# A change to a kernel

A Trainium2 kernel in raw Bass. Each change is traced through the code before it is run; then its result is given, and at the end why.

## The inputs

From the reference program:

~~~python
kernel_name = 'mk_decoder_postln_d2_seqx_r8_0c5b99'
~~~

The reference program's inputs, by name, type and shape:

~~~text
x: float32 [32, 64, 128]
ctx_1024: float32 [32, 64, 128]
L0_attn_Wq: float32 [128, 128]
L0_attn_Wk: float32 [128, 128]
L0_attn_Wv: float32 [128, 128]
L0_attn_Wo: float32 [128, 128]
L0_xattn_Wq: float32 [128, 128]
L0_xattn_Wk: float32 [128, 128]
L0_xattn_Wv: float32 [128, 128]
L0_xattn_Wp: float32 [128, 128]
L0_xattn_bp: float32 [128]
L0_xattn_ln_g: float32 [8]
L0_xattn_ln_b: float32 [8]
L0_ffn_w_gate: float32 [352, 128]
L0_ffn_w_up: float32 [352, 128]
L0_ffn_w_down: float32 [128, 352]
L1_attn_cpe1_w: float32 [128, 1, 3]
L1_attn_cpe1_b: float32 [128]
L1_attn_norm1_g: float32 [128]
L1_attn_norm1_b: float32 [128]
L1_attn_in_w: float32 [128, 128]
L1_attn_in_b: float32 [128]
L1_attn_actp_w: float32 [128, 128]
L1_attn_actp_b: float32 [128]
L1_attn_dwc_w: float32 [128, 1, 3]
L1_attn_dwc_b: float32 [128]
L1_attn_qk_w: float32 [128, 256]
L1_attn_qk_b: float32 [256]
L1_attn_lepe_w: float32 [128, 1, 3]
L1_attn_lepe_b: float32 [128]
L1_attn_out_w: float32 [128, 128]
L1_attn_out_b: float32 [128]
L1_attn_cpe2_w: float32 [128, 1, 3]
L1_attn_cpe2_b: float32 [128]
L1_attn_norm2_g: float32 [128]
L1_attn_norm2_b: float32 [128]
L1_attn_fc1_w: float32 [128, 512]
L1_attn_fc1_b: float32 [512]
L1_attn_fc2_w: float32 [512, 128]
L1_attn_fc2_b: float32 [128]
L1_xattn_Wq: float32 [128, 128]
L1_xattn_bq: float32 [128]
L1_xattn_Wk: float32 [128, 128]
L1_xattn_bk: float32 [128]
L1_xattn_Wv: float32 [128, 128]
L1_xattn_bv: float32 [128]
L1_xattn_Wo: float32 [128, 128]
L1_xattn_bo: float32 [128]
L1_ffn_W_router: float32 [128, 8]
L1_ffn_W_gate: float32 [8, 128, 256]
L1_ffn_b_gate: float32 [8, 256]
L1_ffn_W_up: float32 [8, 128, 256]
L1_ffn_b_up: float32 [8, 256]
L1_ffn_W_out: float32 [8, 256, 128]
L1_ffn_b_out: float32 [8, 128]
~~~

## The kernel

This version passes the check below. Parts that the changes do not touch are left out, as marked.

~~~python
from contextlib import ExitStack
import numpy as np
import concourse.bass as bass
from concourse import mybir
F32 = mybir.dt.float32
BF16 = mybir.dt.bfloat16
I32 = mybir.dt.int32
U32 = mybir.dt.uint32
ALU = mybir.AluOpType
ACT = mybir.ActivationFunctionType
AX = mybir.AxisListType.X
B, S, D = 32, 64, 128
H, DK = 16, 8
P = 128
TILES = 2
TOK = TILES * P
SEQ = TOK // S
XBANK = -(-SEQ * 128 // 512)
CHUNKS = B * S // TOK
GROUPS, GH = 4, 4
PAIRS = H // 2
EPS = 1e-5
FFN, FFN_PAD, BLOCK = 352, 384, 16
KC = FFN_PAD // P
HID = 512
EXPERTS, EM = 8, 256
ABOVE_TIE = float(np.float32(1.0 - 2.0 ** -23))
MAGIC = 1.5 * 2.0 ** 22
COLS = ["x_ln_g", "x_ln_b", "cpe1_b", "n1_g", "n1_b", "in_b", "actp_b", "dwc_b", "q_b", "k_b", "lepe_b",
        "out_b", "cpe2_b", "n2_g", "n2_b", "fc2_b", "bq", "bk", "bv",
        "cpe1_w0", "cpe1_w1", "cpe1_w2", "dwc_w0", "dwc_w1", "dwc_w2", "lepe_w0", "lepe_w1", "lepe_w2",
        "cpe2_w0", "cpe2_w1", "cpe2_w2"]
COL = {n: k for k, n in enumerate(COLS)}
MATS = ["a0_q", "a0_qs", "a0_k", "a0_ks", "a0_v", "a0_o", "a1_q", "a1_k", "a1_v", "a1_o",
        "in", "actp", "q", "k", "out", "a2_q", "a2_k", "a2_v", "a2_o"]
MAT = {n: k for k, n in enumerate(MATS)}
TABLES = [("ident", P), ("rope", P), ("diag", P), ("cos_q", S), ("sin_q", S), ("cos_k", S), ("sin_k", S),
          ("head", H), ("member", GH), ("iota", EXPERTS)]
TAB, _w = {}, 0
for _n, _c in TABLES:
    TAB[_n] = (_w, _w + _c)
    _w += _c
TABLE_W = _w
WINDOW = 12
def spans_of(numbers):
    spans = []
    for n in sorted(numbers):
        if spans and spans[-1].stop == n:
            spans[-1] = range(spans[-1].start, n + 1)
        else:
            spans.append(range(n, n + 1))
    return spans
def tile_phases(parts, last):
    return [0.3 + sum(w for k, w in enumerate(parts) if 0 <= u - k < TILES) for u in range(TILES + last)]
Q = TILES / 4
ATTENTION_TILES = tile_phases([2.6, 0.9, 2.1, 0.3, 0.5], 5)
PHASES = {
# ... lines 58 to 61 left out
    "linear": [w * Q for w in (2.0, 3.0, 1.5, 5.0, 3.5, 2.5, 4.0, 2.0, 2.0, 4.0, 3.0, 1.5, 2.0, 3.5, 2.5, 4.0)],
    "experts": [1.0 * Q, 3.5, 3.5] + [2.6 * Q] * (2 * EXPERTS) + [3.0 * Q],
    "weights": [4.0, 1.0, 4.0],
}
FRONT = PHASES["a0"] + PHASES["a1"] + PHASES["ffn"]
BACK = PHASES["linear"] + PHASES["a2"] + PHASES["experts"]
def weave(front, back):
    at = []
    for half, costs in ((0, front), (1, back)):
        done = 0.0
        for c in costs:
            at.append(((done + c / 2) / sum(costs), half))
            done += c
    return [half for _, half in sorted(at)]
def run(front, back, order):
    halves = (front, back)
    for half in order:
        next(halves[half])
    for h in halves:
        assert next(h, "done") == "done", "a phase is left"
def nothing():
    return
    yield
class Half:
    pass
def decoder(nc, x_in, ctx_in, mats_in, cols_in, fp4_gu_in, fp4_d_in, fc1_in, fc1b_in, fc2_in, bp_in, bo_in,
            router_in, wg_in, wu_in, eb_in, wo_in, bout_in, tables_in, cmask_in, identb_in, out):
    with ExitStack() as ctx:
        def sb(name, shape, dt=F32):
            return ctx.enter_context(nc.sbuf_tensor(name, shape, dt))
        def sem(name):
            return ctx.enter_context(nc.semaphore(name))
        cleared = []
        def signal(name):
            s = sem(name)
            cleared.append(s)
            return s
        mats = sb("mats", [P, len(MATS), P])
        cols = sb("cols", [P, len(COLS)])
        tabs = sb("tabs", [P, TABLE_W])
        cmask = sb("cmask", [P, S], BF16)
        identb = sb("identb", [P, P], BF16)
        fp4_gu = sb("fp4_gu", [P, 2 * KC, P])
        fp4_d = sb("fp4_d", [P, FFN_PAD])
        gu_w = sb("gu_w", [P, 2 * FFN_PAD])
        d_w = sb("d_w", [P, KC, P])
        fc1 = sb("fc1", [P, HID])
        fc1b = sb("fc1b", [P, HID // P])
        fc2 = sb("fc2", [P, HID // P, P])
        bp = sb("bp", [P, P])
        bo = sb("bo", [P, P])
        router = sb("router", [P, EXPERTS])
        wg = sb("wg", [P, EXPERTS, EM])
        wu = sb("wu", [P, EXPERTS, EM])
        eb = sb("eb", [P, 2, EXPERTS * 2])
        wo = sb("wo", [P, EXPERTS * 2, P])
        bout = sb("bout", [EXPERTS, P])
        cw1 = sb("cw1", [P, 2])
        minus_half = sb("minus_half", [P, TILES])
        eps = sb("eps", [P, TILES])
        xin = sb("xin", [P, TILES, P])
        cin = sb("cin", [P, TILES, P])
        xout = sb("xout", [P, TILES, P])
        def half(name, bank):
            h = Half()
            h.bank = bank
            h.x = sb(name + "x", [P, TILES, P])
            h.xT = sb(name + "xT", [P, TOK])
            h.cT = sb(name + "cT", [P, TOK])
            h.resid = sb(name + "resid", [P, TILES, P])
            h.qT = sb(name + "qT", [P, TOK])
            h.kT = sb(name + "kT", [P, TOK])
            h.q4 = sb(name + "q4", [P, GROUPS, TOK])
            h.k4 = sb(name + "k4", [P, SEQ, GH, S])
            h.v2_all = sb(name + "v2", [P, SEQ * H + WINDOW - 2, DK + 1])
            h.v2 = h.v2_all[:, 0:SEQ * H, :].rearrange("p (b h) e -> p b h e", h=H)
            h.probs = sb(name + "probs", [P, 2, H, S])
            h.pT = sb(name + "pT", [P, 2, PAIRS, P])
            h.row_max = sb(name + "row_max", [P, 2, H])
            h.rden = sb(name + "rden", [P, 2, H])
            h.heads = sb(name + "heads", [P, 2, P])
            h.headsT = sb(name + "headsT", [P, 2, P])
            h.r = sb(name + "r", [P, 2, P])
            h.st = sb(name + "st", [P, 2, 6])
            h.mv = sb(name + "mv", [P, 2, 2])
            h.rs = sb(name + "rs", [P, 2])
            h.xt_turned = signal(name + "xt_turned")
            h.xt_here = signal(name + "xt_here")
            h.summed = signal(name + "summed")
            h.stat = signal(name + "stat")
            h.mean_here = signal(name + "mean_here")
            h.eps_added = signal(name + "eps_added")
            h.rstd_here = signal(name + "rstd_here")
            h.x_new = signal(name + "x_new")
            h.resid_here = signal(name + "resid_here")
            h.q_proj = signal(name + "q_proj")
            h.k_proj = signal(name + "k_proj")
            h.v_proj = signal(name + "v_proj")
            h.q_here = signal(name + "q_here")
            h.k_here = signal(name + "k_here")
            h.q4_here = signal(name + "q4_here")
            h.k4_here = signal(name + "k4_here")
            h.v2_here = signal(name + "v2_here")
            h.scores = signal(name + "scores")
            h.max_here = signal(name + "max_here")
            h.shifted = signal(name + "shifted")
            h.exped = signal(name + "exped")
            h.p_turned = signal(name + "p_turned")
            h.pT_here = signal(name + "pT_here")
            h.mixed = signal(name + "mixed")
            h.den_here = signal(name + "den_here")
            h.heads_here = signal(name + "heads_here")
            h.heads_turned = signal(name + "heads_turned")
            h.headsT_here = signal(name + "headsT_here")
            h.projected = signal(name + "projected")
            return h
        F, K = half("f_", 0), half("b_", 4)
        t_cos = sb("t_cos", [P, TOK])
        t_sin = sb("t_sin", [P, TOK])
        qk = sb("qk", [P, 2, TILES * H, DK])
        qk2 = sb("qk2", [P, 2, TILES * H, DK])
        qks = sb("qks", [P, 2 * TILES * H])
        qkv = sb("qkv", [P, 2 * TILES * H])
        qky = sb("qky", [P, 2 * TILES * H])
        qkt = sb("qkt", [P, 2 * TILES * H])
        QW = 2 * KC * P
        qmax = sb("qmax", [P, QW // BLOCK])
        qrcp = sb("qrcp", [P, QW // BLOCK])
        qv = sb("qv", [P, QW])
        qe = sb("qe", [P, QW])
        xq = sb("xq", [P, TILES, P])
        sg = sb("sg", [P, 2, FFN])
        hq = sb("hq", [P, 2, FFN_PAD])
        hT = sb("hT", [P, 2, FFN_PAD])
        a0 = sb("a0", [P, TOK])
        a1 = sb("a1", [P, TOK])
        nt = sb("nt", [P, TILES, P])
        nst = sb("nst", [P, TILES, 6])
        nmv = sb("nmv", [P, TILES, 2])
        nrs = sb("nrs", [P, TILES])
        xn = sb("xn", [P, TOK])
        act_res = sb("act_res", [P, TOK])
        y0 = sb("y0", [P, TOK])
        y1 = sb("y1", [P, TOK])
        xi = sb("xi", [P, TOK])
        e_q = sb("e_q", [P, TOK])
        e_k = sb("e_k", [P, TOK])
        l_q = sb("l_q", [P, TOK])
        l_k = sb("l_k", [P, TOK])
        q_rope = sb("q_rope", [P, TOK])
        k_rope = sb("k_rope", [P, TILES, P])
        vz = sb("vz", [P, TILES, 2, P])
        kvd = sb("kvd", [P, SEQ, P])
        ksum = sb("ksum", [P, SEQ])
        kmd = sb("kmd", [P, SEQ, H])
        zden = sb("zden", [P, TILES * H])
        att = sb("att", [P, TILES, P])
        lep = sb("lep", [P, TOK])
        gel = sb("gel", [P, HID // P, TOK])
        lg = sb("lg", [P, TILES, EXPERTS])
        top = sb("top", [P, TILES, 8])
        topi = sb("topi", [P, TILES, 8], U32)
        topf = sb("topf", [P, TILES, 2])
        small = sb("small", [P, TILES, 4])
        ew = sb("ew", [P, TILES, EXPERTS])
        ew2 = sb("ew2", [P, TILES, EXPERTS])
        ewT = sb("ewT", [EXPERTS, TOK])
        esg = sb("esg", [P, 2, TOK])
        ehid = sb("ehid", [P, 2, 2, TOK])
        acc = sb("acc", [P, TILES, P])
        ps = ctx.enter_context(nc.psum_tensor("ps", [P, 8, 512], F32))
        def col(name):
            return cols[:, COL[name]:COL[name] + 1]
        def mat(name):
            return mats[:, MAT[name], :]
        def tab(name):
            a, b = TAB[name]
            return tabs[:, a:b]
        def seqs(t):
            return t.rearrange("p (b n) -> p b n", n=S)
        def tile(t):
            return slice(P * t, P * t + P)
        ident = tab("ident")
        mats_here = sem("mats_here")
        tabs_here = sem("tabs_here")
        fp4_here = sem("fp4_here")
        biases_here = sem("biases_here")
        late_here = sem("late_here")
# ... lines 250 to 327 left out
        ENGINES = ("pe", "act", "dve", "pool")
        through = {e: signal("through_" + e) for e in ENGINES}
        opened = {e: sem("opened_" + e) for e in ENGINES}
        spans = spans_of([s.num for s in cleared])
        BOTH = weave(FRONT, BACK)
        FIRST = weave(FRONT, PHASES["weights"])
        LAST = weave([], BACK)
        block = ctx.enter_context(nc.Block())
        @block.sync
        def _(sp):
            def tiles(dram, c):
                return dram.rearrange("(c t p) d -> c p t d", t=TILES, p=P)[c]
            def prefetch(c):
                sp.wait_ge(ct_turned, 1)
                sp.sem_clear(c_here)
                sp.dma_start(cin[:, :, :], tiles(ctx_in, c)).then_inc(c_here, 16)
                sp.wait_ge(F.summed, TILES)
                sp.sem_clear(x_here)
                sp.dma_start(xin[:, :, :], tiles(x_in, c)).then_inc(x_here, 16)
            def close_segment():
                for t in through.values():
                    sp.wait_ge(t, 1)
                for span in spans:
                    sp.sem_clear(span)
            def open_segment():
                for t in opened.values():
                    sp.sem_inc(t, 1)
# ... lines 355 to 361 left out
            open_segment()
            sp.dma_start(fp4_gu[:, :, :], fp4_gu_in).then_inc(fp4_here, 16)
            sp.dma_start(fp4_d[:, :], fp4_d_in).then_inc(fp4_here, 16)
            sp.dma_start(bp[:, :], bp_in.partition_broadcast(P)).then_inc(biases_here, 16)
            sp.dma_start(bo[:, :], bo_in.partition_broadcast(P)).then_inc(biases_here, 16)
# ... lines 367 to 369 left out
            for dst, src in late:
                sp.dma_start(dst, src).then_inc(late_here, 16)
            sp.wait_ge(late_here, 16 * len(late))
            sp.wait_ge(xout_free, 16)
            prefetch(1)
# ... lines 375 to 390 left out
        def _(pe):
            def turn_x(h, sub, src, bank):
                for t in range(TILES):
                    if sub:
                        pe.wait_ge(h.x_new, (sub - 1) * TILES + t + 1)
                    ins = pe.transpose(ps[:, bank, tile(t)], src[:, t, :], ident)
                ins.then_inc(h.xt_turned, 1)
            def values(h, src, w, bank):
                for b in range(SEQ):
                    for half in range(2):
                        ins = pe.matmul(ps[S * half:S * half + S, bank + b // 4, tile(b % 4)],
                                        src[:, S * b:S * b + S], mat(w), start=True, stop=True)
                ins.then_inc(h.v_proj, 1)
            def attention_tiles(h, n, sub, causal, w_out):
                B0 = h.bank
                base = n * TILES
                def turn_probs(t, part):
                    pe.wait_ge(h.exped, base + t + 1)
                    if n or t or part:
                        pe.wait_ge(h.pT_here, 2 * (base + t) + part)
                    for j in range(4):
                        ins = pe.transpose(ps[:, B0 + 2, tile(j)],
                                           h.probs[:, t % 2, 8 * part + 2 * j:8 * part + 2 * j + 2, :]
                                           .rearrange("p h k -> p (h k)"), ident)
                    ins.then_inc(h.p_turned, 1)
# ... lines 416 to 429 left out
                for u in range(TILES + 5):
# ... lines 431 to 455 left out
                    if 0 <= u - 2 < TILES:
# ... lines 457 to 462 left out
                        for j in range(PAIRS):
                            for b in range(2):
                                v0 = (2 * t + b) * H + 2 * j
                                ins = pe.matmul(ps[S * b:S * b + S, B0 + 3, 18 * j:18 * j + WINDOW * (DK + 1)],
                                                h.pT[:, t % 2, j, S * b:S * b + S],
                                                h.v2_all[:, v0:v0 + WINDOW, :].rearrange("p h e -> p (h e)"),
                                                start=True, stop=True, skip_group_check=True)
                        ins.then_inc(h.mixed, 1)
                    yield
            def self_attention():
# ... lines 473 to 476 left out
                ins.then_inc(ct_turned, 1)
                turn_x(F, 0, xin, 3)
                yield
                pe.wait_ge(mats_here, 16)
                pe.wait_ge(F.xt_here, 1)
                pe.wait_ge(ct_here, 1)
                pe.matmul(ps[:, 0, 0:TOK], mat("a0_q"), F.xT[:, :], start=True, stop=True)
                pe.matmul(ps[:, 1, 0:TOK], mat("a0_qs"), F.xT[:, :], start=True, stop=True).then_inc(F.q_proj, 1)
                yield
                pe.matmul(ps[:, 2, 0:TOK], mat("a0_k"), F.xT[:, :], start=True, stop=True)
                pe.matmul(ps[:, 3, 0:TOK], mat("a0_ks"), F.xT[:, :], start=True, stop=True).then_inc(F.k_proj, 1)
                yield
                pe.wait_ge(F.q_here, 1)
                values(F, F.xT, "a0_v", 0)
                pe.wait_ge(F.k_here, 1)
                yield
                pe.wait_ge(zeros_set, 1)
                yield from attention_tiles(F, 0, 0, True, "a0_o")
            def cross_attention():
                turn_x(F, 1, F.x, 3)
                yield
                pe.wait_ge(F.xt_here, 2)
                for j, (src, w, sig) in enumerate(((F.xT, "a1_q", F.q_proj), (F.cT, "a1_k", F.k_proj))):
                    for t in range(TILES):
                        ins = pe.matmul(ps[:, j, tile(t)], src[:, tile(t)], mat(w), start=True, stop=True)
                    ins.then_inc(sig, 1)
                values(F, F.cT, "a1_v", 2)
                yield
                yield
                yield
                yield
                pe.wait_ge(hln, 20)
                for j in range(2):
                    for t in range(TILES):
                        ins = pe.transpose(ps[:, j, tile(t)], qk[:, j, H * t:H * t + H, :].rearrange("p h d -> p (h d)"),
                                           ident)
                ins.then_inc(qk_turned, 1)
                yield
                yield from attention_tiles(F, 1, 1, False, "a1_o")
# ... lines 516 to 550 left out
            def ffn_weights():
                yield
                pe.wait_ge(fp4_w_ready, 1)
                for c in range(2 * KC):
                    pe.transpose(ps[:, 4 + c // 4, tile(c % 4)], fp4_gu[:, c, :], ident)
                for c in range(KC):
                    ins = pe.transpose(ps[:, 6, tile(c)], fp4_d[:, tile(c)], ident)
                ins.then_inc(fp4_w_turned, 1)
                yield
                yield
            def turn_tokens(src, bank):
                for t in range(TILES):
                    ins = pe.transpose(ps[:, bank, tile(t)], src[:, tile(t)], ident)
                return ins
            def turn_back(n, bank):
                pe.wait_ge(n_done, n + 1)
                for t in range(TILES):
                    ins = pe.transpose(ps[:, bank, tile(t)], nt[:, t, :], ident)
                ins.then_inc(n_back, 1)
            def linear_block():
# ... lines 571 to 627 left out
                def fc1_part(m):
                    if m >= 2:
                        pe.wait_ge(gelu_here, m - 1)
                    pe.matmul(ps[:, 6 + m % 2, 0:TOK], fc1[:, tile(m)], xn[:, :], start=True, stop=True).then_inc(fc1_done, 1)
                def fc2_part(m):
                    pe.wait_ge(gelu_here, m + 1)
                    return pe.matmul(ps[:, 4, 0:TOK], fc2[:, m, :], gel[:, m, :], start=m == 0, stop=m == HID // P - 1)
                fc1_part(0)
                fc1_part(1)
# ... lines 637 to 642 left out
                fc2_part(2)
                fc2_part(3).then_inc(fc2_done, 1)
                yield
                pe.wait_ge(blk_here, 1)
                for t in range(TILES):
                    ins = pe.transpose(ps[:, 5, tile(t)], y1[:, tile(t)], ident)
                ins.then_inc(K.projected, TILES)
                yield
            def causal_cross_attention():
                turn_x(K, 1, K.x, 7)
                yield
                pe.wait_ge(K.xt_here, 2)
                pe.matmul(ps[:, 4, 0:TOK], mat("a2_q"), K.xT[:, :], start=True, stop=True).then_inc(K.q_proj, 1)
                pe.matmul(ps[:, 5, 0:TOK], mat("a2_k"), K.cT[:, :], start=True, stop=True).then_inc(K.k_proj, 1)
                values(K, K.cT, "a2_v", 6)
                yield
                yield from attention_tiles(K, 0, 1, True, "a2_o")
            def experts():
                turn_x(K, 2, K.x, 7)
                yield
                pe.wait_ge(K.xt_here, 3)
                for t in range(TILES):
                    ins = pe.matmul(ps[:, 6, EXPERTS * t:EXPERTS * t + EXPERTS], K.xT[:, tile(t)], router[:, :],
                                    start=True, stop=True)
                ins.then_inc(logits, 1)
                yield
                yield
                def out_part(e):
                    pe.wait_ge(e_hid, 2 * e + 2)
                    if e:
                        pe.wait_ge(e_acc, TILES * (e + 1))
                    for t in range(TILES):
                        for m in range(2):
                            ins = pe.matmul(ps[:, 6, tile(t)], ehid[:, e % 2, m, tile(t)], wo[:, 2 * e + m, :],
                                            start=m == 0, stop=m == 1)
                    ins.then_inc(e_out, 1)
                for n in range(2 * EXPERTS):
                    if n:
                        pe.wait_ge(e_hid, n)
                    for k, w in enumerate((wg, wu)):
                        ins = pe.matmul(ps[:, 4 + k, 0:TOK], w[:, n // 2, P * (n % 2):P * (n % 2) + P], K.xT[:, :],
                                        start=True, stop=True)
                    ins.then_inc(e_proj, 1)
                    if n == 0:
                        pe.wait_ge(ew_here, 1)
                        for t in range(TILES):
                            ins = pe.transpose(ps[0:EXPERTS, 7, tile(t)], ew[:, t, :], ident)
                        ins.then_inc(ew_turned, 1)
                    if n == 1:
                        pe.wait_ge(ewT_here, 1)
                        for t in range(TILES):
                            ins = pe.matmul(ps[:, 7, tile(t)], ewT[:, tile(t)], bout[:, :], start=True, stop=True)
                        ins.then_inc(bias_mix, 1)
                    if n >= 2 and n % 2 == 0:
                        out_part(n // 2 - 1)
                    yield
                out_part(EXPERTS - 1)
                yield
            def front():
                yield from self_attention()
                yield from cross_attention()
                yield from ffn()
            def back():
                yield from linear_block()
                yield from causal_cross_attention()
                yield from experts()
            def segment(a, b, order):
                pe.wait_ge(opened["pe"], 1)
                pe.sem_clear(opened["pe"])
                run(a, b, order)
                pe.drain().then_inc(through["pe"], 1)
# ... lines 714 to 720 left out
        def _(act):
            def take_x(h, n, bank):
                act.wait_ge(h.xt_turned, n)
                act.activation(h.xT[:, :], ps[:, bank, 0:TOK], ACT.Copy).then_inc(h.xt_here, 1)
            def take_values(h, n, bank):
                act.wait_ge(h.v_proj, n + 1)
                act.wait_ge(zeros_set, 1)
                for half in range(2):
                    rows = slice(S * half, S * half + S)
                    for q in range(XBANK):
                        ins = act.activation(
                            h.v2[rows, 4 * q:4 * q + 4, half::2, 0:DK],
                            ps[rows, bank + q, :].rearrange("p (b j s d) -> p b j s d", b=4, s=2, d=DK)[:, :, :, half, :],
                            ACT.Copy)
                ins.then_inc(h.v2_here, 1)
            def spread_queries(h, n):
                act.wait_ge(h.q_here, n + 1)
                for g in range(GROUPS):
                    rows = slice(32 * g, 32 * g + 32)
                    ins = act.activation(h.q4[rows, g, :], h.qT[rows, :], ACT.Copy)
                ins.then_inc(h.q4_here, 1)
            def spread_keys(h, n):
                act.wait_ge(h.k_here, n + 1)
                for m in range(GH):
                    ins = act.activation(h.k4[:, :, m, :], seqs(h.kT[:, :]), ACT.Copy, scale=tab("member")[:, m:m + 1])
                ins.then_inc(h.k4_here, 1)
            def attention_tiles(h, n, bias=None):
                B0 = h.bank
                base = n * TILES
                def take_probs(t, part):
                    act.wait_ge(h.p_turned, 2 * (base + t) + part + 1)
                    if t >= 2:
                        act.wait_ge(h.mixed, base + t - 1)
                    act.activation(h.pT[:, t % 2, 4 * part:4 * part + 4, :].rearrange("p j q -> p (j q)"), ps[:, B0 + 2, :],
                                   ACT.Copy).then_inc(h.pT_here, 1)
                for u in range(TILES + 5):
                    if 0 <= u - 1 < TILES:
                        take_probs(u - 1, 0)
                    if 0 <= u - 3 < TILES:
                        t = u - 3
                        act.wait_ge(h.heads_turned, base + t + 1)
                        if bias is None:
                            ins = act.activation(h.headsT[:, t % 2, :], ps[:, B0 + 3, 0:P], ACT.Copy)
                        else:
                            ins = act.activation(h.headsT[:, t % 2, :], ps[:, B0 + 3, 0:P], ACT.Identity, bias=bias)
                        ins.then_inc(h.headsT_here, 1)
                    if 0 <= u - 1 < TILES:
                        take_probs(u - 1, 1)
                    if u < TILES:
                        act.wait_ge(h.shifted, base + u + 1)
                        act.activation(h.probs[:, u % 2, :, :], h.probs[:, u % 2, :, :], ACT.Exp).then_inc(h.exped, 1)
                    yield
            def hand_over():
                act.activation(K.x[:, :, :], F.x[:, :, :], ACT.Copy)
                act.activation(K.cT[:, :], F.cT[:, :], ACT.Copy).then_inc(handed, 1)
            def self_attention(with_back):
                if with_back:
                    act.wait_ge(handed, 1)
                act.wait_ge(ct_turned, 1)
                act.activation(F.cT[:, :], ps[:, 0, 0:TOK], ACT.Copy).then_inc(ct_here, 1)
                take_x(F, 1, 3)
                yield
                spread_queries(F, 0)
                yield
                spread_keys(F, 0)
                yield
                take_values(F, 0, 0)
                yield
                yield from attention_tiles(F, 0)
            def cross_attention():
                take_x(F, 2, 3)
                yield
                take_values(F, 1, 2)
                yield
                act.wait_ge(hln, 3)
                act.activation(qk2[:, :, :, :], qk[:, :, :, :], ACT.Square).then_inc(squared, 1)
                yield
                yield
                yield
                act.wait_ge(qk_turned, 1)
                act.activation(F.qT[:, :], ps[:, 0, 0:TOK], ACT.Identity, scale=col("x_ln_g"), bias=col("x_ln_b")).then_inc(F.q_here, 1)
                act.activation(F.kT[:, :], ps[:, 1, 0:TOK], ACT.Identity, scale=col("x_ln_g"), bias=col("x_ln_b")).then_inc(F.k_here, 1)
                spread_queries(F, 1)
                spread_keys(F, 1)
                yield
                yield from attention_tiles(F, 1)
            def ffn():
                yield
                take_x(F, 3, 3)
                yield
                for u in range(TILES + 3):
                    if u < TILES:
                        act.wait_ge(gated, u + 1)
                        if u >= 2:
                            act.wait_ge(hidden, u - 1)
                        act.activation(sg[:, u % 2, :], ps[:, 0, 0:FFN], ACT.Silu).then_inc(silu_here, 1)
                    if 0 <= u - 1 < TILES:
                        t = u - 1
                        act.wait_ge(hq_turned, t + 1)
                        if t >= 2:
                            act.wait_ge(F.projected, 2 * TILES + t - 1)
                        act.activation(hT[:, t % 2, :], ps[:, 2, 0:FFN_PAD], ACT.Copy).then_inc(hT_here, 1)
                    yield
            def ffn_weights():
                yield
                act.wait_ge(fp4_w_turned, 1)
                act.activation(gu_w[:, 0:4 * P], ps[:, 4, :], ACT.Copy)
                act.activation(gu_w[:, 4 * P:6 * P], ps[:, 5, 0:2 * P], ACT.Copy)
                act.activation(d_w[:, :, :], ps[:, 6, 0:KC * P].rearrange("p (c n) -> p c n", n=P),
                               ACT.Copy).then_inc(fp4_w_here, 1)
                yield
                yield
            def linear_block():
# ... lines 834 to 863 left out
                act.wait_ge(roped, 1)
                act.activation(k_rope[:, :, :].rearrange("p t e -> p (t e)"), ps[:, 4, 0:TOK], ACT.Copy).then_inc(rope_here, 1)
                act.wait_ge(roped, 2)
                act.activation(q_rope[:, :], ps[:, 5, 0:TOK], ACT.Copy).then_inc(rope_here, 1)
# ... lines 868 to 876 left out
                act.activation(xn[:, :], ps[:, 5, 0:TOK], ACT.Identity, scale=col("n2_g"), bias=col("n2_b")).then_inc(n_here, 1)
                yield
                for m in range(HID // P):
                    act.wait_ge(fc1_done, m + 1)
                    act.activation(gel[:, m, :], ps[:, 6 + m % 2, 0:TOK], ACT.Gelu, bias=fc1b[:, m:m + 1]).then_inc(gelu_here, 1)
                    if m % 2:
                        yield
                yield
                yield
            def causal_cross_attention():
                take_x(K, 2, 7)
                yield
                take_values(K, 0, 6)
                spread_queries(K, 0)
                spread_keys(K, 0)
                yield
                yield from attention_tiles(K, 0, col("bv"))
            def experts():
                take_x(K, 3, 7)
                yield
                act.wait_ge(rt, 2)
                act.activation(lg[:, :, :], lg[:, :, :], ACT.Exp).then_inc(r_exp, 1)
                yield
                yield
                for n in range(2 * EXPERTS):
                    act.wait_ge(e_proj, n + 1)
                    if n >= 2:
                        act.wait_ge(e_hid, n - 1)
                    act.activation(esg[:, n % 2, :], ps[:, 4, 0:TOK], ACT.Silu, bias=eb[:, 0, n:n + 1]).then_inc(e_silu, 1)
                    if n == 0:
                        act.wait_ge(ew_turned, 1)
                        act.activation(ewT[:, :], ps[0:EXPERTS, 7, 0:TOK], ACT.Copy).then_inc(ewT_here, 1)
                    yield
                yield
            def front(with_back):
                yield from self_attention(with_back)
                yield from cross_attention()
                yield from ffn()
            def back():
                yield from linear_block()
                yield from causal_cross_attention()
                yield from experts()
            def segment(a, b, order, with_back=True):
                act.wait_ge(opened["act"], 1)
                act.sem_clear(opened["act"])
                if with_back:
                    hand_over()
                run(a, b, order)
                act.drain().then_inc(through["act"], 1)
# ... lines 926 to 931 left out
        def _(dve):
            def quantize(src, dst, blocks, sig, count, phase=None):
                n = blocks * BLOCK
                v, e = qv[:, 0:n], qe[:, 0:n]
                v3 = v.rearrange("p (b k) -> p b k", k=BLOCK)
                m, rc = qmax[:, 0:blocks], qrcp[:, 0:blocks]
                def over(t):
                    return t.rearrange("p (b o) -> p b o", o=1).to_broadcast([P, blocks, BLOCK])
# ... lines 940 to 946 left out
                dve.wait_ge(sig, count + 4)
                dve.tensor_scalar(e.bitcast(I32), v.bitcast(I32), 0x7F800000, None, ALU.bitwise_and).then_inc(sig, 1)
                dve.wait_ge(sig, count + 5)
                dve.tensor_scalar(e, e, 1.0, MAGIC, ALU.max, ALU.mult).then_inc(sig, 1)
# ... lines 951 to 956 left out
            def sum_norm(h, sub, t, y, res):
                n = sub * TILES + t + 1
                if n >= 3:
                    dve.wait_ge(h.x_new, n - 2)
                dve.tensor_tensor(h.r[:, t % 2, :], y, res, ALU.add).then_inc(h.summed, 1)
                dve.wait_ge(h.summed, n)
                dve.bn_stats(h.st[:, t % 2, :], h.r[:, t % 2, :]).then_inc(h.stat, 1)
                dve.wait_ge(h.stat, n)
                dve.bn_aggr(h.mv[:, t % 2, :], h.st[:, t % 2, :]).then_inc(h.mean_here, 1)
            def norm_x(h, sub, t, src=None, dst=None):
                dve.wait_ge(h.rstd_here, sub * TILES + t + 1)
                dve.tensor_scalar((h.x if dst is None else dst)[:, t, :], h.r[:, t % 2, :] if src is None else src,
                                  h.mv[:, t % 2, 0:1], h.rs[:, t % 2:t % 2 + 1], ALU.subtract, ALU.mult).then_inc(h.x_new, 1)
            def attention_tiles(h, n, sub, res):
                B0 = h.bank
                base = n * TILES
                for u in range(TILES + 5):
                    if 0 <= u - 4 < TILES:
                        dve.wait_ge(h.projected, sub * TILES + u - 3)
                        if u == 4 and res is h.resid:
                            dve.wait_ge(h.resid_here, 1)
                        sum_norm(h, sub, u - 4, ps[:, B0 + 3, P:2 * P], res[:, u - 4, :])
                    if 0 <= u - 5:
                        norm_x(h, sub, u - 5)
                    if u < TILES:
                        t = u
                        dve.wait_ge(h.scores, base + t + 1)
                        s3 = ps[:, B0:B0 + 2, :].rearrange("p b (h k) -> p (b h) k", k=S)
                        dve.tensor_reduce(h.row_max[:, t % 2, :], s3, AX, ALU.max).then_inc(h.max_here, 1)
                        dve.wait_ge(h.max_here, base + t + 1)
                        if t >= 2:
                            dve.wait_ge(h.p_turned, 2 * (base + t - 2) + 2)
                        dve.tensor_tensor(
                            h.probs[:, t % 2, :, :], s3,
                            h.row_max[:, t % 2, :].rearrange("p (h o) -> p h o", o=1).to_broadcast([P, H, S]),
                            ALU.subtract).then_inc(h.shifted, 1)
                    if 0 <= u - 2 < TILES:
                        t = u - 2
                        dve.wait_ge(h.mixed, base + t + 1)
                        m3 = ps[:, B0 + 3, 0:H * (DK + 1)].rearrange("p (h e) -> p h e", e=DK + 1)
                        inv = h.rden[:, t % 2, :].rearrange("p (h o) -> p h o", o=1)
                        dve.reciprocal(inv, m3[:, :, DK:DK + 1]).then_inc(h.den_here, 1)
                        dve.wait_ge(h.den_here, base + t + 1)
                        dve.tensor_tensor(h.heads[:, t % 2, :].rearrange("p (h d) -> p h d", d=DK), m3[:, :, 0:DK],
                                          inv.to_broadcast([P, H, DK]), ALU.mult).then_inc(h.heads_here, 1)
                    yield
            def rotated(j, sig, dst, here, bank, which):
                dve.wait_ge(sig, 1)
                if j:
                    dve.wait_ge(F.q_here, 1)
                for k, (d, table) in enumerate(((t_cos, "cos_"), (t_sin, "sin_"))):
                    dve.tensor_tensor(seqs(d[:, :]), seqs(ps[:, bank + k, 0:TOK]),
                                      tab(table + which).rearrange("p (o n) -> p o n", o=1).to_broadcast([P, SEQ, S]),
                                      ALU.mult).then_inc(rot, 1)
                dve.wait_ge(rot, 2 * j + 2)
                dve.tensor_tensor(dst[:, :], t_cos[:, :], t_sin[:, :], ALU.add).then_inc(here, 1)
            def self_attention(with_back):
                yield
                rotated(0, F.q_proj, F.qT, F.q_here, 0, "q")
                yield
                rotated(1, F.k_proj, F.kT, F.k_here, 2, "k")
                yield
                yield
                if with_back:
                    dve.wait_ge(handed, 1)
                yield from attention_tiles(F, 0, 0, xin)
            def cross_attention():
                G = 2 * TILES * H
                src = ps[:, 0:2, 0:TOK].rearrange("p j (h d) -> p j h d", d=DK)
                flat = qk[:, :, :, :].rearrange("p j h d -> p (j h) d")
                flat2 = qk2[:, :, :, :].rearrange("p j h d -> p (j h) d")
                def over(t):
                    return t[:, :].rearrange("p (h o) -> p h o", o=1).to_broadcast([P, G, DK])
                def newton(count):
                    dve.wait_ge(hln, count)
                    dve.tensor_tensor(qkt[:, :], qky[:, :], qky[:, :], ALU.mult).then_inc(hln, 1)
                    dve.wait_ge(hln, count + 1)
                    dve.scalar_tensor_tensor(qkt[:, :], qkt[:, :], -0.5, qkv[:, :], ALU.mult, ALU.mult).then_inc(hln, 1)
                    dve.wait_ge(hln, count + 2)
                    dve.scalar_tensor_tensor(qky[:, :], qkt[:, :], 1.5, qky[:, :], ALU.add, ALU.mult).then_inc(hln, 1)
                yield
                dve.wait_ge(F.q_proj, 2)
                dve.wait_ge(F.k_proj, 2)
                dve.tensor_reduce(qks[:, :].rearrange("p (j h) -> p j h", j=2), src, AX, ALU.add).then_inc(hln, 1)
                dve.wait_ge(hln, 1)
                dve.tensor_scalar(qks[:, :], qks[:, :], 1.0 / DK, None, ALU.mult).then_inc(hln, 1)
                yield
                dve.wait_ge(hln, 2)
                dve.tensor_tensor(qk[:, :, :, :], src, qks[:, :].rearrange("p (j h o) -> p j h o", j=2, o=1)
                                  .to_broadcast([P, 2, TILES * H, DK]), ALU.subtract).then_inc(hln, 1)
                dve.wait_ge(squared, 1)
                dve.tensor_reduce(qkv[:, :], flat2, AX, ALU.add).then_inc(hln, 1)
                yield
                dve.wait_ge(hln, 4)
                dve.tensor_scalar(qkv[:, :], qkv[:, :], 1.0 / DK, EPS, ALU.mult, ALU.add).then_inc(hln, 1)
                dve.wait_ge(hln, 5)
                dve.tensor_scalar(qkt[:, :].bitcast(I32), qkv[:, :].bitcast(I32), 1, None, ALU.logical_shift_right).then_inc(hln, 1)
                dve.wait_ge(hln, 6)
                dve.tensor_scalar(qky[:, :].bitcast(I32), qkt[:, :].bitcast(I32), -1.0, float(0x5F3759DF),
                                  ALU.mult, ALU.add).then_inc(hln, 1)
                newton(7)
                newton(10)
                yield
                newton(13)
                newton(16)
                dve.wait_ge(hln, 19)
                dve.tensor_tensor(flat, flat, over(qky), ALU.mult).then_inc(hln, 1)
                yield
                yield
                yield from attention_tiles(F, 1, 1, F.resid)
            def ffn():
# ... lines 1068 to 1073 left out
                for u in range(TILES + 3):
# ... lines 1075 to 1079 left out
                    if u < TILES:
                        t = u
                        dve.wait_ge(silu_here, t + 1)
                        if t >= 2:
                            dve.wait_ge(hq_turned, t - 1)
                        dve.tensor_tensor(hq[:, t % 2, 0:FFN], sg[:, t % 2, :], ps[:, 1, 0:FFN], ALU.mult).then_inc(hidden, 1)
                        dve.wait_ge(hidden, t + 1)
                        if t:
# ... lines 1088 to 1090 left out
                        h3 = hq[:, t % 2, 0:FFN].rearrange("p (b k) -> p b k", k=BLOCK)
                        quantize(h3, h3, FFN // BLOCK, fq, 8 * (t + 1)).then_inc(hq_here, 1)
                    yield
            def ffn_weights():
                dve.wait_ge(fp4_here, 32)
                gu3 = fp4_gu[:, :, :].rearrange("p c (b k) -> p (c b) k", k=BLOCK)
                quantize(gu3, gu3, 2 * KC * P // BLOCK, once, 0).then_inc(once, 1)
                dve.wait_ge(once, 9)
                d3 = fp4_d[:, :].rearrange("p (b k) -> p b k", k=BLOCK)
                quantize(d3, d3, FFN_PAD // BLOCK, once, 9).then_inc(fp4_w_ready, 1)
                dve.wait_ge(fp4_w_ready, 1)
                yield
                yield
                yield
            def taps(n, dst, src, w):
                dve.wait_ge(conv_mid, n + 1)
                dve.scalar_tensor_tensor(seqs(dst)[:, :, 1:S], seqs(src)[:, :, 0:S - 1], col(w + "_w0"),
                                         seqs(dst)[:, :, 1:S], ALU.mult, ALU.add).then_inc(conv_left, 1)
                dve.wait_ge(conv_left, n + 1)
                dve.scalar_tensor_tensor(seqs(dst)[:, :, 0:S - 1], seqs(src)[:, :, 1:S], col(w + "_w2"),
                                         seqs(dst)[:, :, 0:S - 1], ALU.mult, ALU.add).then_inc(conv_done, 1)
# ... lines 1112 to 1125 left out
            def linear_block():
# ... lines 1127 to 1153 left out
                dve.wait_ge(l_den, 1)
                dve.tensor_scalar(zden[:, :], ps[:, 4, 0:TILES * H], 1e-6, None, ALU.add).then_inc(z_here, 1)
                dve.wait_ge(z_here, 1)
                dve.reciprocal(zden[:, :], zden[:, :]).then_inc(z_here, 1)
# ... lines 1158 to 1191 left out
            def causal_cross_attention():
                yield
                dve.wait_ge(K.q_proj, 1)
                dve.tensor_scalar(K.qT[:, :], ps[:, 4, 0:TOK], col("bq"), float(DK) ** -0.5, ALU.add, ALU.mult).then_inc(K.q_here, 1)
                dve.wait_ge(K.k_proj, 1)
                dve.tensor_scalar(K.kT[:, :], ps[:, 5, 0:TOK], col("bk"), None, ALU.add).then_inc(K.k_here, 1)
                yield
                yield from attention_tiles(K, 0, 1, K.resid)
            def experts():
                count = [0]
                def step(ins):
                    count[0] += 1
                    ins.then_inc(rt, 1)
                    dve.wait_ge(rt, count[0])
                def over(t):
                    return t.to_broadcast([P, TILES, EXPERTS])
                def flat(k):
                    return small[:, :, k:k + 1].rearrange("p t o -> p (t o)")
                yield
# ... lines 1211 to 1239 left out
                def add_expert(e):
                    dve.wait_ge(e_out, e + 1)
                    for t in range(TILES):
                        dve.wait_ge(e_acc, TILES * e + t + 1)
                        dve.scalar_tensor_tensor(acc[:, t, :], ps[:, 6, tile(t)], ew[:, t, e:e + 1], acc[:, t, :],
                                                 ALU.mult, ALU.add).then_inc(e_acc, 1)
                for n in range(2 * EXPERTS):
# ... lines 1247 to 1249 left out
                    dve.scalar_tensor_tensor(ehid[:, (n // 2) % 2, n % 2, :], ps[:, 5, 0:TOK], eb[:, 1, n:n + 1],
                                             esg[:, n % 2, :], ALU.add, ALU.mult).then_inc(e_hid, 1)
                    if n == 1:
                        dve.wait_ge(bias_mix, 1)
                        for t in range(TILES):
                            dve.tensor_tensor(acc[:, t, :], ps[:, 7, tile(t)], K.x[:, t, :], ALU.add).then_inc(e_acc, 1)
                    if n >= 2 and n % 2 == 0:
                        add_expert(n // 2 - 1)
# ... lines 1258 to 1260 left out
                for u in range(TILES + 1):
                    if u < TILES:
                        n = 2 * TILES + u + 1
                        dve.wait_ge(e_acc, TILES * EXPERTS + u + 1)
                        dve.wait_ge(K.x_new, n - 2)
                        dve.bn_stats(K.st[:, u % 2, :], acc[:, u, :]).then_inc(K.stat, 1)
                        dve.wait_ge(K.stat, n)
                        dve.bn_aggr(K.mv[:, u % 2, :], K.st[:, u % 2, :]).then_inc(K.mean_here, 1)
# ... lines 1269 to 1271 left out
            def front(with_back):
                yield from self_attention(with_back)
                yield from cross_attention()
                yield from ffn()
            def back():
                yield from linear_block()
                yield from causal_cross_attention()
                yield from experts()
            def segment(a, b, order):
                dve.wait_ge(opened["dve"], 1)
                dve.sem_clear(opened["dve"])
                run(a, b, order)
                dve.drain().then_inc(through["dve"], 1)
# ... lines 1285 to 1294 left out
            dve.tensor_scalar(cw1[:, 0:1], col("cpe1_w1"), 1.0, None, ALU.add)
            dve.tensor_scalar(cw1[:, 1:2], col("cpe2_w1"), 1.0, None, ALU.add).then_inc(zeros_set, 1)
            segment(front(False), ffn_weights(), FIRST)
            with dve.Fori(0, CHUNKS - 1):
# ... lines 1299 to 1302 left out
            def rstd(h, sub, t):
                n = sub * TILES + t + 1
                pool.wait_ge(h.mean_here, n)
                pool.tensor_tensor(h.rs[:, t % 2:t % 2 + 1], h.mv[:, t % 2, 1:2], eps[:, 0:1], ALU.add).then_inc(h.eps_added, 1)
                pool.wait_ge(h.eps_added, n)
                pool.tensor_tensor(h.rs[:, t % 2:t % 2 + 1], h.rs[:, t % 2:t % 2 + 1], minus_half[:, 0:1],
                                   ALU.pow).then_inc(h.rstd_here, 1)
            def block_rstd(n):
                pool.wait_ge(n_mean, n + 1)
                pool.tensor_tensor(nrs[:, :].rearrange("p (t o) -> p t o", o=1), nmv[:, :, 1:2],
                                   eps[:, :].rearrange("p (t o) -> p t o", o=1), ALU.add).then_inc(n_eps, 1)
                pool.wait_ge(n_eps, n + 1)
                pool.tensor_tensor(nrs[:, :], nrs[:, :], minus_half[:, :], ALU.pow).then_inc(n_rstd, 1)
            def residual(h, sub, bias):
                for t in range(TILES):
                    pool.wait_ge(h.x_new, (sub - 1) * TILES + t + 1)
                pool.tensor_tensor(h.resid[:, :, :], h.x[:, :, :],
                                   bias[:, :].rearrange("p (o d) -> p o d", o=1).to_broadcast([P, TILES, P]),
                                   ALU.add).then_inc(h.resid_here, 1)
            def attention_tiles(h, sub):
                for u in range(TILES + 5):
                    if 0 <= u - 4 < TILES:
                        rstd(h, sub, u - 4)
                    yield
# ... lines 1327 to 1357 left out
            def idle():
                for _ in PHASES["weights"]:
                    yield
            def segment(a, b, order):
                pool.wait_ge(opened["pool"], 1)
                pool.sem_clear(opened["pool"])
                run(a, b, order)
                pool.drain().then_inc(through["pool"], 1)
# ... lines 1366 to 1392 left out
    return np.concatenate([t[n].astype(np.float32) for n, _ in TABLES], axis=1), causal, np.eye(P)
def kernel(**inputs):
# ... lines 1395 to 1405 left out
    col = {"x_ln_g": np.tile(a["L0_xattn_ln_g"], H), "x_ln_b": np.tile(a["L0_xattn_ln_b"], H),
# ... lines 1407 to 1414 left out
    def rows(w, chunks):
        return w.reshape(chunks, P, -1).transpose(1, 0, 2)
# ... lines 1417 to 1435 left out
    for name, v in arrays.items():
        v = np.ascontiguousarray(v)
        feed["in_" + name] = v
        aps.append(nc.dram_tensor("in_" + name, v.shape, mybir.dt.from_np(v.dtype), kind="ExternalInput").ap())
    out = nc.dram_tensor("out_x", (B * S, D), F32, kind="ExternalOutput").ap()
# ... lines 1441 to 1444 left out
~~~

## The check

Each version is built for the chip and then run in the instruction-level simulator with its race detector on. The run must end, and the outputs must be finite and agree with the reference within bounds. A version can fail by a data race, a semaphore race, a deadlock, NaN or inf, wrong values, a read of memory that it has not written, or a refusal by the build. The simulator fills memory that was never written with NaN and refuses most reads of bytes that still belong to an earlier tile.

## Change 1, to the kernel above

~~~diff
--- before.py
+++ after.py
@@ -12,7 +12,7 @@
 B, S, D = 32, 64, 128
 H, DK = 16, 8
 P = 128
-TILES = 2
+TILES = 4
 TOK = TILES * P
 SEQ = TOK // S
 XBANK = -(-SEQ * 128 // 512)
@@ -92,6 +92,14 @@
         def sem(name):
             return ctx.enter_context(nc.semaphore(name))
         cleared = []
+        def placed(t, at, *shape):
+            size = int(np.prod(shape))
+            letters = "abc"[:len(t.shape) - 1]
+            flat = t[(slice(None),) * len(t.shape)].rearrange(f"p {' '.join(letters)} -> p ({' '.join(letters)})")
+            assert at + size <= flat.shape[1]
+            names = "uvw"[:len(shape)]
+            return flat[:, at:at + size].rearrange(f"p ({' '.join(names)}) -> p {' '.join(names)}",
+                                                   **dict(zip(names, shape)))
         def signal(name):
             s = sem(name)
             cleared.append(s)
@@ -101,8 +109,6 @@
         tabs = sb("tabs", [P, TABLE_W])
         cmask = sb("cmask", [P, S], BF16)
         identb = sb("identb", [P, P], BF16)
-        fp4_gu = sb("fp4_gu", [P, 2 * KC, P])
-        fp4_d = sb("fp4_d", [P, FFN_PAD])
         gu_w = sb("gu_w", [P, 2 * FFN_PAD])
         d_w = sb("d_w", [P, KC, P])
         fc1 = sb("fc1", [P, HID])
@@ -176,10 +182,12 @@
             h.projected = signal(name + "projected")
             return h
         F, K = half("f_", 0), half("b_", 4)
-        t_cos = sb("t_cos", [P, TOK])
-        t_sin = sb("t_sin", [P, TOK])
-        qk = sb("qk", [P, 2, TILES * H, DK])
-        qk2 = sb("qk2", [P, 2, TILES * H, DK])
+        fp4_gu = placed(K.k4, 0, 2 * KC, P)
+        fp4_d = placed(K.k4, 2 * KC * P, FFN_PAD)
+        t_cos = placed(F.pT, 0, TOK)
+        t_sin = placed(F.pT, TOK, TOK)
+        qk = placed(F.probs, 0, 2, TILES * H, DK)
+        qk2 = placed(F.probs, 2 * TOK, 2, TILES * H, DK)
         qks = sb("qks", [P, 2 * TILES * H])
         qkv = sb("qkv", [P, 2 * TILES * H])
         qky = sb("qky", [P, 2 * TILES * H])
@@ -190,9 +198,9 @@
         qv = sb("qv", [P, QW])
         qe = sb("qe", [P, QW])
         xq = sb("xq", [P, TILES, P])
-        sg = sb("sg", [P, 2, FFN])
+        sg = placed(F.k4, 0, 2, FFN)
         hq = sb("hq", [P, 2, FFN_PAD])
-        hT = sb("hT", [P, 2, FFN_PAD])
+        hT = placed(F.k4, 2 * FFN, 2, FFN_PAD)
         a0 = sb("a0", [P, TOK])
         a1 = sb("a1", [P, TOK])
         nt = sb("nt", [P, TILES, P])
@@ -209,15 +217,15 @@
         l_q = sb("l_q", [P, TOK])
         l_k = sb("l_k", [P, TOK])
         q_rope = sb("q_rope", [P, TOK])
-        k_rope = sb("k_rope", [P, TILES, P])
+        k_rope = placed(K.pT, 2 * TOK, TILES, P)
         vz = sb("vz", [P, TILES, 2, P])
-        kvd = sb("kvd", [P, SEQ, P])
+        kvd = placed(K.pT, 0, SEQ, P)
         ksum = sb("ksum", [P, SEQ])
         kmd = sb("kmd", [P, SEQ, H])
         zden = sb("zden", [P, TILES * H])
-        att = sb("att", [P, TILES, P])
+        att = placed(K.pT, 3 * TOK, TILES, P)
         lep = sb("lep", [P, TOK])
-        gel = sb("gel", [P, HID // P, TOK])
+        gel = placed(K.probs, 0, HID // P, TOK)
         lg = sb("lg", [P, TILES, EXPERTS])
         top = sb("top", [P, TILES, 8])
         topi = sb("topi", [P, TILES, 8], U32)
@@ -225,10 +233,10 @@
         small = sb("small", [P, TILES, 4])
         ew = sb("ew", [P, TILES, EXPERTS])
         ew2 = sb("ew2", [P, TILES, EXPERTS])
-        ewT = sb("ewT", [EXPERTS, TOK])
-        esg = sb("esg", [P, 2, TOK])
-        ehid = sb("ehid", [P, 2, 2, TOK])
-        acc = sb("acc", [P, TILES, P])
+        ewT = placed(K.k4, 3 * TOK, TOK)[0:EXPERTS, :]
+        esg = placed(K.k4, 0, 2, TOK)
+        ehid = placed(K.pT, 0, 2, 2, TOK)
+        acc = placed(K.k4, 2 * TOK, TILES, P)
         ps = ctx.enter_context(nc.psum_tensor("ps", [P, 8, 512], F32))
         def col(name):
             return cols[:, COL[name]:COL[name] + 1]
@@ -493,7 +501,7 @@
                 pe.wait_ge(zeros_set, 1)
                 yield from attention_tiles(F, 0, 0, True, "a0_o")
             def cross_attention():
-                turn_x(F, 1, F.x, 3)
+                turn_x(F, 1, F.x, 2)
                 yield
                 pe.wait_ge(F.xt_here, 2)
                 for j, (src, w, sig) in enumerate(((F.xT, "a1_q", F.q_proj), (F.cT, "a1_k", F.k_proj))):
@@ -658,7 +666,7 @@
                 yield
                 yield from attention_tiles(K, 0, 1, True, "a2_o")
             def experts():
-                turn_x(K, 2, K.x, 7)
+                turn_x(K, 2, K.x, 6)
                 yield
                 pe.wait_ge(K.xt_here, 3)
                 for t in range(TILES):
@@ -788,7 +796,7 @@
                 yield
                 yield from attention_tiles(F, 0)
             def cross_attention():
-                take_x(F, 2, 3)
+                take_x(F, 2, 2)
                 yield
                 take_values(F, 1, 2)
                 yield
@@ -892,7 +900,7 @@
                 yield
                 yield from attention_tiles(K, 0, col("bv"))
             def experts():
-                take_x(K, 3, 7)
+                take_x(K, 3, 6)
                 yield
                 act.wait_ge(rt, 2)
                 act.activation(lg[:, :, :], lg[:, :, :], ACT.Exp).then_inc(r_exp, 1)
~~~

### Trace

1. The diff, hunk by hunk.
 - `TILES` goes from 2 to 4, so TOK = 512, SEQ = 8, XBANK = 2 and CHUNKS = 4.
 - `placed` is added: it returns a view of an existing tensor, starting at an element offset.
 - `fp4_gu` and `fp4_d` move into K.k4.
 - `t_cos` and `t_sin` move into F.pT. `qk` and `qk2` move into F.probs.
 - `sg` and `hT` move into F.k4.
 - `k_rope`, `kvd` and `att` move into K.pT. `gel` moves into K.probs.
 - `ewT`, `esg` and `acc` move into K.k4. `ehid` moves into K.pT.
 - The turn of F.x in cross attention goes from bank 3 to bank 2, on PE and on ACT.
 - The turn of K.x in experts goes from bank 7 to bank 6, on both engines.

2. View bounds, in fp32 elements. k4 is 8·4·64 = 2048, probs 2·16·64 = 2048, pT 2·8·128 = 2048.
 - fp4: 768 + 384 = 1152. Rope temporaries: 1024. qk and qk2: 1024 + 1024 = 2048.
 - sg ends at 704 and hT at 704 + 768 = 1472.
 - kvd covers 0..1024, k_rope 1024..1536, att 1536..2048. gel is 4·512 = 2048.
 - esg covers 0..1024, acc 1024..1536, ewT 1536..2048. ehid is 2048.

 All fit, and views live in the same phase do not overlap. `ewT` starts at partition 0, a legal start.

3. SBUF space, in fp32 words per partition.
 - Weights, tables and x buffers: 13521.
 - One half: 3072 (six TOK tensors) + 2048 + 2048 + 1242 + 2048 + 2048 + 850 = 13356, so two are 26712.
 - qks to hq: 512 + 96 + 1536 + 512 + 768 = 3424.
 - a0 to ew2, without the moved tensors: 8612.

 The total is 52269 words, or 209076 bytes. The Trainium skill's SBUF page gives about 208 KiB usable. That leaves about 3,700 bytes, room for modest padding, so the kernel fits on what is printed.

4. Do PSUM shapes survive TOK = 512? `ps[:, 0, 0:TOK]` is exactly one 2 KiB bank. `values` uses `bank + b // 4` with b up to 7: banks 0–1, 2–3 and 6–7. `take_values` loops q over XBANK = 2 and reads the same pairs. The mix window's last v0 is 7·16 + 14 = 126; plus 12 gives 138, the length of `v2_all`. No index runs over.

5. Why bank 2 in cross attention? `turn_x` waits for `x_new` one tile at a time. On DVE, `norm_x(0)` at u = 5 follows `sum_norm(1)`, but with four tiles `sum_norm(3)` at u = 7 may still be reading `ps[:, 3, P:2P]`. Bank 3 would therefore collide. In bank 2 the last reader is `take_probs(3, 1)` on ACT. The attention chain from pT through mix, heads and projection precedes `x_new`, though its PE waits are partly left out. The next PE write to banks 2 and 3 is `values(F, F.cT, "a1_v", 2)`, behind `pe.wait_ge(F.xt_here, 2)`. That requires ACT to have read bank 2 and, through `xt_turned`, all four `x_new`, so `sum_norm(3)` is finished with bank 3.

6. Is the unchanged `take_x(F, 3, 3)` in ffn the same hazard, left behind? ACT yields once before it, and `xq` exists as quantized x, so the turn appears to take `xq` after quantization. PE's and DVE's opening lines of ffn are left out. A turn of `xq` would follow normalization of all four tiles. No fault can be rested on the printed lines.

7. Experts in bank 6: the previous owner is the probability turn, read by ACT before the last mix. The logits use bank 6 only after `pe.wait_ge(K.xt_here, 3)`. The earlier `turn_x(K, 1, K.x, 7)` keeps bank 7, because its residual sum follows the transpose into bank 5. Gelu's read of bank 7 at m = 3 precedes `fc2_part(3)` through `gelu_here` 4. That ordering holds.

8. Front views. `t_cos` and `t_sin` are last read before `k_here`; ACT's pT writes come after scores, which need the spread q and k (the score waits are left out). DVE writes `qk` after `q_proj` 2, which PE issues after the self-attention transposes of probs. The TensorE page says matmuls complete in program order, so those reads are over. ACT writes `qk2` after `hln` 3, which carries the same order. New probs are written after `scores` of n = 1, behind the transposes of `qk`; DVE's reads of `qk2` are earlier on its own FIFO and feed those scores. ACT writes `sg` after `gated` and `hT` after `hq_turned`, both PE events later than the score reads of F.k4.

9. Back views.
 - `fp4_gu` and `fp4_d`: their DMA, quantization and turns run in the first segment, whose back half is only weights. `through` and `opened` separate the later K.k4 writes from it.
 - `kvd`, `k_rope` and `att` precede attention. PE is their expected consumer, in left-out lines; ACT writes pT only after a later PE event.
 - `gel` is read by `fc2_part` on PE before scores release DVE's probs writes.
 - `ehid`, `esg`, `acc` and `ewT` are written after `e_proj`, `bias_mix` or `ew_turned`, all later than the PE reads of pT and k4.

 Across chunks the segment barrier closes reuse, since every engine drains before `through`. `spread_keys` writes all of k4, so no persistent zeros are lost; q4 and hq, written only in part, are not aliased.

10. Two-slot rings, middle and last trips. At t = 2, probs waits `p_turned` base·2 + 2, and pT waits `mixed` base + 1; t = 3 adds two and one. In `sum_norm`, n = 3 waits `x_new` 1, given by `norm_x(0)` at u = 5, before `sum_norm(2)` at u = 6: no circle. `sg` at u = 2 waits `hidden` 1, and `hT` at t = 2 waits `F.projected` 9, tile 0's FFN projection. For experts, n = 9 needs `x_new` 7, which causal cross attention gives, and n = 12 needs 10, which the loop over TILES + 1 appears meant to supply; its norm lines are left out.

 Does bank 3 cope when mix(2) at u = 4 meets projection(0)? Two tiles never had that overlap. The deciding PE lines 416–462 are left out; the printed `t >= 2` guards elsewhere show a layout written for more tiles, but this stays the main unknown.

11. Weighing: no printed line shows a fault. The riskiest new access is `qk` over F.probs, closed by `dve.wait_ge(F.q_proj, 2)` behind PE's in-order transposes. Remaining doubt is in unseen attention and linear-block waits, where a bank conflict would be the likeliest failure. The forecast is a pass.

Verdict before the run: it passes the check (chance of passing: 77 in 100).

### Result

The version passed the check.

## Why change 1 passed

A near version failed with a data race:

~~~text
PsumBankConflict: PSUM bank conflict (core 0): DVE READ(ps) and the earlier PE WRITE(ps) both use PSUM bank 3, partitions 0-31, and nothing orders them: the earlier instruction is PE instruction #174 and engine DVE is only synchronized with PE instructions through #172.
Prior Instruction I-380 :  PE Matmult wait:S[f_x_new]>=2 out=[dt.float32@ps_set+1664:[[4096, 128], [1, 128]]] in=[dt.float32@tabs_set:[[668, 128], [1, 128]], dt.float32@f_x_set+128:[[512, 128], [1, 128]]] start_tensor_calc=True stop_tensor_calc=True is_transpose=True tile_size=(128, 128) tile_position=(0, 0) 
[cut]
~~~

From that version to this one:

~~~diff
--- before.py
+++ after.py
@@ -502,5 +502,5 @@
                 yield from attention_tiles(F, 0, 0, True, "a0_o")
             def cross_attention():
-                turn_x(F, 1, F.x, 3)
+                turn_x(F, 1, F.x, 2)
                 yield
                 pe.wait_ge(F.xt_here, 2)
@@ -667,5 +667,5 @@
                 yield from attention_tiles(K, 0, 1, True, "a2_o")
             def experts():
-                turn_x(K, 2, K.x, 7)
+                turn_x(K, 2, K.x, 6)
                 yield
                 pe.wait_ge(K.xt_here, 3)
@@ -797,5 +797,5 @@
                 yield from attention_tiles(F, 0)
             def cross_attention():
-                take_x(F, 2, 3)
+                take_x(F, 2, 2)
                 yield
                 take_values(F, 1, 2)
@@ -901,5 +901,5 @@
                 yield from attention_tiles(K, 0, col("bv"))
             def experts():
-                take_x(K, 3, 7)
+                take_x(K, 3, 6)
                 yield
                 act.wait_ge(rt, 2)
~~~

The easiest place to break is the turn of `F.x` after self-attention. `turn_x` waits for one tile at a time: `pe.wait_ge(h.x_new, (sub - 1) * TILES + t + 1)`. On DVE, `norm_x` of tile 1 runs at u = 6 and raises `x_new` to 2. `sum_norm` of tile 3 reads `ps[:, B0 + 3, P:2 * P]` only at u = 7.

In the near version, PE's tile-1 transpose therefore writes bank 3 while DVE may be reading it. The message agrees: a PE transpose with `wait:S[f_x_new]>=2`, output element 1664 = 3·512 + 128, DVE synchronized only through #172. The DVE read is likely tile 3's; its instruction is cut off.

With two tiles, `sum_norm` of tile 1 comes before `norm_x` of tile 0, and its `dve.wait_ge(h.summed, n)` ends the read before any `x_new`.

Here `turn_x(F, 1, F.x, 2)` and `take_x(F, 2, 2)` keep the early transposes off bank 3. Its next PE write, in `values`, waits for `xt_here` 2, which needs all four `x_new`. The 7-to-6 move does likewise for the back half; its conflict is likely, not run separately.

The rule, from the PSUM skill page and the message: two engines must not touch one bank and quadrant unordered. The simulator pass settles nothing about the chip.

The trace in hindsight. The forecast was right. Step 5 decided it: it named the early `x_new`, `sum_norm(3)` at u = 7 and bank 3, as the near run then showed. Step 7 justified bank 6 but did not spell out the same hazard in bank 7.

No conclusion is found false, but step 5's reason for bank 2 is loose: tile 0's transpose waits only for the first `x_new`, and no printed line puts tile 3's mix before it. What should order `take_probs(3, 1)` before the turn is PE's own mix of tile 3, earlier in its program order, whose wait is in left-out lines. The 52269 words and 209076 bytes recount correctly, as do step 10's wait values.

Steps 5, 6, 8, 9 and 10 leaned partly on left-out lines. The pass settles step 3's padding, and in the simulator step 6's ffn turn in bank 3 and step 10's mix against projection. Step 11 ranked `qk` over `F.probs` as riskiest; the near run shows the bank choice mattered.

To carry over. When a tile count grows in a pipelined loop, check whether per-tile signals now let the next phase write a PSUM bank before this phase's last tile has been read from it.
